# A change to a kernel

A Trainium2 kernel in raw Bass. Each change is traced through the code before it is run; then its result is given, and at the end why.

## The inputs

From the reference program:

~~~python
kernel_name = 'mk_vit_tower_d1_tok_img1024_r4_007efb'
~~~

The reference program's inputs, by name, type and shape:

~~~text
x: float32 [64, 3, 96, 96]
L0_tok_W: float32 [256, 768]
L0_tok_b: float32 [256]
L0_attn_g1: float32 [256]
L0_attn_b1: float32 [256]
L0_attn_Wa: float32 [256, 256]
L0_attn_ba: float32 [256]
L0_attn_Wb: float32 [256, 256]
L0_attn_bb: float32 [256]
L0_attn_Wc: float32 [256, 256]
L0_attn_bc: float32 [256]
L0_attn_g2: float32 [256]
L0_attn_b2: float32 [256]
L0_attn_W1: float32 [256, 1024]
L0_attn_bm1: float32 [1024]
L0_attn_W2: float32 [1024, 256]
L0_attn_bm2: float32 [256]
L0_ffn_w_q: float32 [256, 2048]
L0_ffn_bn_gamma: float32 [2048]
L0_ffn_bn_beta: float32 [2048]
L0_ffn_keys: float32 [8, 64, 2, 128]
L0_ffn_down_embed: float32 [4096, 256]
L0_ffn_up_embed: float32 [4096, 256]
~~~

## The kernel

This version passes the check below. Parts that the changes do not touch are left out, as marked.

~~~python
from contextlib import ExitStack
import numpy as np
import concourse.bass as bass
from concourse import mybir
ALU = mybir.AluOpType
ACT = mybir.ActivationFunctionType
AX_X = mybir.AxisListType.X
F32 = mybir.dt.float32
F16 = mybir.dt.float16
U32 = mybir.dt.uint32
P = 128
IMAGES, SEQ, DIM, PATCH = 64, 36, 256, 768
TOKENS = IMAGES * SEQ
TILES = TOKENS // P
HALVES = 2
BT = 3
BLK = BT * P
BPH = TILES // HALVES // BT
HT = BT * BPH
DC = DIM // P
KC = PATCH // P
HID = 1024
HC = HID // P
HEADS, NKEYS, TOPK = 8, 64, 8
PH = 2 * HEADS
QC = PH * P
PICKS = HEADS * TOPK
EA, EB = 128, 32
GB = 2
GT = GB * P
NBLK = TOKENS // GT
PAIRS = P // 2
# ... lines 33 to 57 stand in the diff
OB = 3
LOOP_CHAIN = 42
TOPK_LINKS, HOT_LINKS = 15, 7
assert OUT_USES % OB == 0
def vit_tower_kernel(nc, t):
    ctx = ExitStack()
    with ctx:
        def sem(name):
            return ctx.enter_context(nc.semaphore(name))
        def sb(name, shape, dt=F32):
            return ctx.enter_context(nc.sbuf_tensor(name, shape, dt))
        ps = ctx.enter_context(nc.psum_tensor("ps", [P, 8, 512], F32))
        down_w = sb("down_w", [P, DC, EB, EA])
# ... lines 71 to 77 stand in the diff
            n = int(np.prod(shape)) // (2 if dt == F16 else 1)
            v = arena[:, at[0]:at[0] + n]
            at[0] += n
            assert at[0] <= ARENA, at[0]
            if dt != F32:
                v = v.bitcast(dt)
            if len(shape) == 2:
                v = v.rearrange("p (a b) -> p a b", a=shape[0])
            elif len(shape) == 3:
                v = v.rearrange("p (a b c) -> p a b c", a=shape[0], b=shape[1])
            elif len(shape) == 4:
                v = v.rearrange("p (a b c d) -> p a b c d", a=shape[0], b=shape[1], c=shape[2])
# ... lines 90 to 107 stand in the diff
        pos_row = carve(DIM)
        mlp_bias = carve(DIM)
        shift = carve(DIM)
        at[0] = 0
        w_q_t = carve(PH, DIM)
        keys_t = carve(PH, NKEYS)
        keys_s = carve(PH, NKEYS)
        assert at[0] <= tail_end
# ... lines 116 to 127 stand in the diff
        sims = carve(PH * NKEYS)
        pair_sums = carve(HEADS, TOPK * TOPK)
        out_row = carve(2, DIM)
        res_row = carve(2, DIM)
        equal = sims[:, 0:PICKS * TOPK].rearrange("p (n j) -> p n j", j=TOPK)
        picked = sims[:, PICKS * TOPK:].rearrange("p (n j) -> p n j", j=TOPK)
        feat2 = sb("feat2", [P, 2, DC, GT])
        w_sim = sb("w_sim", [P, DC, PH * NKEYS])
        sim_bias = sb("sim_bias", [P, PH * NKEYS])
        col_par = sb("col_par", [P, 4, DC])
        gate_bias = sb("gate_bias", [P, 3, DC])
        hid_bias = sb("hid_bias", [P, HC])
        bn_par = sb("bn_par", [P, 2, PH])
# ... lines 141 to 145 left out
        first_col = sb("first_col", [P, HALVES, DC])
        sums = sb("sums", [P, DC, TILES // BT])
        mean_c = sb("mean_c", [P, DC])
        delta = sb("delta", [P, DC])
# ... lines 150 to 181 left out
        def row_slot(j):
            return ps[:, j // 2, (j % 2) * DIM:(j % 2) * DIM + DIM]
        def back_slot(j):
            return ps[:, 2 + j // 2, (j % 2) * DIM:(j % 2) * DIM + DIM]
        def col_slot(c):
            return ps[:, 2 + c, 0:BLK]
# ... lines 188 to 201 stand in the diff
        s_rowf = sem("rows_free")
        s_col = sem("cols_ready")
        s_colf = sem("cols_free")
        s_out = sem("outs_ready")
        s_outf = sem("outs_free")
        s_dve = sem("dve_chain")
        s_pool = sem("pool_chain")
        s_var = sem("variance_ready")
        s_rstd = sem("rstd_ready")
        s_hn = sem("hn_ready")
        s_h2 = sem("h2n_ready")
        s_xn = sem("xn_ready")
        s_base = sem("base_ready")
        s_colsb = sem("cols_in_sbuf")
        s_state = sem("state_ready")
        s_hid = sem("hidden_ready")
        s_first = sem("first_column_ready")
        s_cen = sem("centred_ready")
        s_mom = sem("moments_ready")
        s_sp1 = [sem(f"resid_to_dram{k}") for k in range(BPH)]
        s_sp2 = [sem(f"features_to_dram{k}") for k in range(BPH)]
        s_b = sem("barrier_dve")
        s_bpe = sem("barrier_pe")
        s_bpool = sem("barrier_pool")
        s_bact = sem("barrier_act")
        s_qvf = sem("query_moment_free")
        s_f2 = [sem("features2_in0"), sem("features2_in1")]
        s_res = [sem("resid_in0"), sem("resid_in1")]
        s_sim = sem("sims_ready")
        s_simf = sem("sims_free")
        s_d = sem("down_ready")
        s_a = sem("acts_ready")
# ... lines 234 to 240 left out
        s_gf = sem("spread_free")
        s_o = sem("expert_out_ready")
        s_of = sem("expert_out_free")
        s_st = [sem("stored0"), sem("stored1")]
# ... lines 245 to 263 stand in the diff
            sp.dma_start(w_q_t, t["w_q_t"]).then_inc(s_bar, 16)
            sp.dma_start(keys_t, t["keys_t"]).then_inc(s_bar, 16)
            for k in range(BPH):
                sp.wait_ge(s_sp2[k], 16 * (HALVES + 1))
# ... lines 268 to 274 stand in the diff
                sp.dma_start(res_row[:, r], t["resid"][:, r, :]).then_inc(s_res[r], 16)
            def block2(i, par, last):
                for r in range(2):
                    T = 2 * i + r
                    sp.wait_ge(s_of, T + 3)
                    sp.dma_start(t["out"][:, bass.ds(T, 1) if not isinstance(T, int) else slice(T, T + 1), :],
                                 out_row[:, r:r + 1, :]).then_inc(s_st[r], 16)
                    if not last:
                        sp.dma_start(res_row[:, r:r + 1, :],
                                     t["resid"][:, bass.ds(T + 2, 1) if not isinstance(T, int) else slice(T + 2, T + 3), :]) \
                            .then_inc(s_res[r], 16)
            def load2(i, par):
                sp.wait_ge(s_d, 16 * (i - 1))
                off = i * GT
                sp.dma_start(feat2[:, par], t["feat"][:, :, bass.ds(off, GT) if not isinstance(i, int) else slice(off, off + GT)]) \
                    .then_inc(s_f2[par], 16)
            with sp.Fori(0, NBLK - 3, 2) as i:
                for par in range(2):
                    load2(i + par + 2, par)
                    block2(i + par, par, False)
            load2(NBLK - 1, 0)
            for i in range(NBLK - 3, NBLK):
                block2(i, i % 2, i == NBLK - 1)
            for r in range(2):
                sp.wait_ge(s_st[r], 16 + 16 * NBLK)
        @block.gpsimd
        def _(pool):
            chain = [0]
            def link(ins):
                chain[0] += 1
                ins.then_inc(s_pool, 1)
                pool.wait_ge(s_pool, chain[0])
# ... lines 307 to 312 left out
                      allow_small_or_imprecise_dtypes=True).then_inc(s_const, 1)
            pool.iota(iota_row[:, :], pattern=[[1, EA]], base=0, channel_multiplier=0,
                      allow_small_or_imprecise_dtypes=True).then_inc(s_const, 1)
# ... lines 316 to 355 stand in the diff
                pool.wait_ge(s_ex, T + 1)
                pool.tensor_tensor(exps[:, :], row_exp[:, :], exps_in[:, :], ALU.pow).then_inc(s_e, 1)
            with pool.Fori(0, TILES) as T:
                exps_step(T)
        @block.scalar
        def _(act):
# ... lines 362 to 385 stand in the diff
                            act.wait_ge(s_out, hf * OUT_USES + OUT_USE[kind, k] + n + 1)
# ... lines 387 to 399 stand in the diff
                            ins = nc.scalar.activation(feat[:, k, c, :], col_slot(c), ACT.Copy,
                                                       accum_out=sums[:, c, bass.ds(hf * BPH + k, 1)])
                        ins.then_inc(s_colf, 1)
                        if k == 0:
                            act.wait_ge(s_colf, hf * FREES + FREE_USE[kind, k] + 2)
# ... lines 405 to 426 stand in the diff
            pe.sem_inc(s_colf, 1)
            pe.sem_inc(s_outf, OB)
            pe.wait_ge(s_const, 6)
            pe.wait_ge(s_dve, 1)
            nc.tensor.matmul(moments, zero_w[:, :], zero_w[:, 0:1].to_broadcast([P, 512]),
# ... lines 432 to 504 stand in the diff
                            for c in range(DC):
                                ins = nc.tensor.matmul(moments[:, c * DIM:(c + 1) * DIM],
                                                       centred[:, k, j, c * P:(c + 1) * P],
# ... lines 508 to 518 stand in the diff
                    pe.wait_ge(s_qvf, h - OB + 1)
                for c in range(DC):
# ... lines 521 to 544 stand in the diff
            def sim(i, par, tiles):
                for r in tiles:
                    pe.wait_ge(s_simf, 2 * i + r + 1)
                    for n in range(2):
                        for c in range(DC):
                            ins = nc.tensor.matmul(ps[:, 4 + n, :], feat2[:, par, c, r * P:(r + 1) * P],
# ... lines 551 to 564 stand in the diff
                for m in range(3):
                    ins = nc.tensor.transpose(ps[:, 6, m * P:(m + 1) * P],
                                              picks[:, r, m, :, :].rearrange("p a b -> p (a b)"), ident[:, :])
                ins.then_inc(s_v, 1)
            def spread(i, r):
                for ch in range(PAIRS // 8):
                    if ch % 4 == 0:
                        pe.wait_ge(s_oh, (2 * i + r) * 2 + ch // 4 + 1)
                    pe.wait_ge(s_gf, (2 * i + r) * 8 + ch + 1)
# ... lines 574 to 581 left out
            def up(i, par, r):
                pe.wait_ge(s_gf, (2 * i + r) * 8 + 8 + 2)
                pe.wait_ge(s_of, 2 * i + r + 2)
                for b in range(EB):
# ... lines 586 to 595 stand in the diff
                for par in range(2):
                    i, other = i0 + par, 1 - par
                    pe.wait_ge(s_f2[other], i0 * 8 + (16 if par == 0 else 32))
# ... lines 599 to 616 left out
        def _(dve):
# ... lines 618 to 621 left out
            for k in range(BPH):
                dve.sem_inc(s_sp1[k], 16)
            for r in range(2):
                dve.sem_inc(s_st[r], 16)
# ... lines 626 to 628 left out
            with dve.Fori(0, HALVES) as hf:
# ... lines 630 to 635 left out
                def norm(src, dst, done):
# ... lines 637 to 645 left out
                    dve.wait_ge(s_rstd, hf * (4 * BPH) + n_var[0])
                    for j in range(BT):
                        ins = V.tensor_scalar(dst[:, j, :], src[:, j, :], mv[:, j, 0:1], rstd[:, j:j + 1],
                                              ALU.subtract, ALU.mult)
                    if done is None:
# ... lines 651 to 657 stand in the diff
                            if j == 0:
                                dve.wait_ge(s_sp1[k], hf * 16 + 16)
                            V.tensor_tensor(embed[:, k, j, :], row_slot(j), tok_bias, ALU.add).then_inc(s_rowf, 1)
                        dve.wait_ge(s_rowf, (hf * ROW_USES + ROW_USE[kind, k] + 2) * BT)
                        norm(embed[:, k], resid[:, k], None)
                        norm(resid[:, k], normed[:, k], s_hn)
                    elif kind == "G":
                        dve.wait_ge(s_outf, hf * OUT_USES + OUT_USE[kind, k] + 3 * DC + OB)
# ... lines 666 to 677 left out
                        V.tensor_tensor(state[:, k].rearrange(fl), state[:, k].rearrange(fl), c.rearrange(fl),
                                        ALU.mult).then_inc(s_state, 1)
                    elif kind == "C":
                        dve.wait_ge(s_col, hf * COL_USES + COL_USE[kind, k] + 1)
                        V.tensor_tensor(resid[:, k, 0:2, :], resid[:, k, 0:2, :],
                                        ps[:, 2, :].rearrange("p (j n) -> p j n", j=2), ALU.add).then_inc(s_dve, 1)
                        n_chain[0] += 1
                        V.tensor_tensor(resid[:, k, 2, :], resid[:, k, 2, :], back_slot(2), ALU.add) \
                            .then_inc(s_colf, 1)
                        dve.wait_ge(s_dve, hf * LOOP_CHAIN + 1 + n_chain[0])
                        dve.wait_ge(s_colf, hf * FREES + FREE_USE[kind, k] + 2)
                        norm(resid[:, k], normed[:, k], s_h2)
# ... lines 690 to 699 stand in the diff
            done = [1 + HALVES * LOOP_CHAIN]
            def link(ins):
# ... lines 702 to 704 left out
            dve.wait_ge(s_colf, HALVES * FREES + 1)
            link(V.tensor_reduce(mean_c[:, :], sums[:, :, :], AX_X, ALU.add))
            link(V.tensor_scalar(mean_c[:, :], mean_c[:, :], 1.0 / TOKENS, None, ALU.mult))
            V.tensor_tensor(delta[:, :], mean_c[:, :], first_col[:, 0, :], ALU.subtract).then_inc(s_b, 1)
            dve.wait_ge(s_b, 2)
# ... lines 710 to 723 stand in the diff
                    dve.wait_ge(s_qvf, h)
                V.tensor_tensor_reduce(out=junk, in0=ps[:, 4 + h % OB, 0:DIM], in1=w_q_t[:, h, :], scale=1.0,
                                       scalar=0.0, op0=ALU.mult, op1=ALU.add, accum_out=q_var[:, h:h + 1])
                V.tensor_copy(q_mean[:, h:h + 1], ps[:, 4 + h % OB, DIM:DIM + 1]).then_inc(s_qvf, 1)
# ... lines 728 to 730 left out
            V.tensor_tensor(q_scale[:, :], q_scale[:, :], bn_par[:, 0, :], ALU.mult).then_inc(s_b, 1)
            dve.wait_ge(s_b, 5)
            V.tensor_tensor(keys_s, keys_t, q_scale[:, :].unsqueeze(2).to_broadcast([P, PH, NKEYS]),
                            ALU.mult).then_inc(s_b, 1)
            link(V.tensor_tensor(q_tmp[:, :], q_mean[:, :], q_scale[:, :], ALU.mult))
            V.tensor_tensor(q_shift[:, :], bn_par[:, 1, :], q_tmp[:, :], ALU.subtract).then_inc(s_b, 1)
            dve.wait_ge(s_bact, 2)
            dve.wait_ge(s_bpe, 3)
            for k in range(BPH):
                dve.wait_ge(s_sp1[k], 16 * (HALVES + 1))
                dve.wait_ge(s_sp2[k], 16 * (HALVES + 1))
            dve.wait_ge(s_const, 6)
            V.tensor_copy(iota_a, iota_row[:, :].unsqueeze(2).to_broadcast([P, EA, PCH])).then_inc(s_b, 1)
# ... lines 744 to 746 left out
            def topk(T, lk):
                dve.wait_ge(s_sim, T + 1)
                V.tensor_tensor(sims, ps[:, 4:6, :].rearrange("p a b -> p (a b)"), sim_bias[:, :],
                                ALU.add).then_inc(s_simf, 1)
                dve.wait_ge(s_simf, T + 2)
# ... lines 752 to 766 left out
                V.tensor_tensor(exps_in[:, :].rearrange("p (h k) -> p h k", h=HEADS), score[:, :, :],
                                score[:, :, 0:1].to_broadcast([P, HEADS, TOPK]), ALU.subtract).then_inc(s_ex, 1)
# ... lines 769 to 774 left out
                for src, tab, dst in ((pick_a, 0, key_x), (pick_b, HEADS, key_y)):
                    lk(V.tensor_tensor(equal, iota8[:, :].unsqueeze(1).to_broadcast([P, PICKS, TOPK]),
                                       src[:, :].unsqueeze(2).to_broadcast([P, PICKS, TOPK]), ALU.is_equal))
                    lk(V.tensor_tensor(picked.rearrange("p (h k) j -> p h k j", h=HEADS),
                                       equal.rearrange("p (h k) j -> p h k j", h=HEADS),
# ... lines 780 to 786 stand in the diff
                                       in1=upper[:, :].unsqueeze(1).to_broadcast([P, 2, PICKS]),
                                       op0=ALU.mult, op1=ALU.add)
                V.scalar_tensor_tensor(out=picks[:, r, 1, :, :],
                                       in0=upper[:, :].unsqueeze(1).to_broadcast([P, 2, PICKS]),
# ... lines 791 to 796 stand in the diff
                lk(V.reciprocal(inv_z[:, :], norm_z[:, :]))
                lk(V.tensor_scalar(inv_zs[:, :], inv_z[:, :], W_SCALE, None, ALU.mult))
                for m in range(2):
                    ins = V.tensor_tensor(picks[:, r, 2, m, :].rearrange("p (h k) -> p h k", h=HEADS), e3,
                                          inv_zs[:, :].unsqueeze(2).to_broadcast([P, HEADS, TOPK]), ALU.mult)
                ins.then_inc(s_pk, 1)
            def hots(T, lk):
                dve.wait_ge(s_v, T + 1)
# ... lines 805 to 813 left out
                dve.wait_ge(s_vf, T + 2)
# ... lines 815 to 827 left out
            def products(i, par, r):
                dve.wait_ge(s_a, 16 * i + 16 + 2)
                for ch in range(PAIRS // 8):
                    dve.wait_ge(s_g, (2 * i + r) * 8 + ch + 1)
# ... lines 832 to 840 stand in the diff
                dve.wait_ge(s_res[r], 16 * i + 16)
                dve.wait_ge(s_st[r], 16 * i + 16)
                V.scalar_tensor_tensor(out=out_row[:, r, :], in0=ps[:, 7, r * DIM:(r + 1) * DIM],
                                       scalar=1.0 / W_SCALE, in1=res_row[:, r, :], op0=ALU.mult,
                                       op1=ALU.add).then_inc(s_of, 1)
            def linker(first):
                n = [0]
                def lk(ins):
                    n[0] += 1
                    ins.then_inc(s_dve, 1)
                    dve.wait_ge(s_dve, first + n[0])
                return lk, n
# ... lines 853 to 859 stand in the diff
                lk, n = linker(i0 * (2 * per_tile) + pre)
                for par in range(2):
                    i = i0 + par
# ... lines 863 to 874 stand in the diff
            lk, n = linker(pre + last * 2 * per_tile)
            products(last, 0, 0)
            hots(2 * last + 1, lk)
# ... lines 878 to 880 left out
def kernel(x, L0_tok_W, L0_tok_b, L0_attn_g1, L0_attn_b1, L0_attn_Wa, L0_attn_ba, L0_attn_Wb, L0_attn_bb,
# ... lines 882 to 891 left out
    patches = np.asarray(x).reshape(IMAGES, 3, side, 16, side, 16).transpose(0, 2, 4, 3, 5, 1)
    patches = patches.reshape(TILES // BT, BT, P, KC, P).transpose(0, 4, 1, 3, 2)
# ... lines 894 to 896 left out
    w_q = np.asarray(L0_ffn_w_q)
# ... lines 898 to 920 left out
    t["resid"] = nc.dram_tensor("resid_dram", (P, TILES, DIM), F32, kind="Internal").ap()
# ... lines 922 to 927 left out
~~~

## The check

Each version is built for the chip and then run in the instruction-level simulator with its race detector on. The run must end, and the outputs must be finite and agree with the reference within bounds. A version can fail by a data race, a semaphore race, a deadlock, NaN or inf, wrong values, a read of memory that it has not written, or a refusal by the build. The simulator fills memory that was never written with NaN and refuses most reads of bytes that still belong to an earlier tile. The race detector takes semaphore waits and drains, with what follows from them, as order. Queue order serves between TensorE's matmuls and transposes, except in the row-tile case below; on another engine it does not order a compute instruction's write after an earlier compute instruction's read, whatever the distance. It also counts as data races, when nothing orders them, two engines on one PSUM bank and 32-partition quadrant, reads included; two matmuls from different row tiles of one tiling mode into one bank and quadrant; and two Pool instructions in which different Q7 cores both read or both write the same 16 partitions, the cores being counted from each operand's start partition. A wait on an engine's compute instruction covers its earlier compute instructions. Most reads of SBUF or PSUM bytes last written under another tensor's name are refused, padding included.

## Change 1, to the kernel above

~~~diff
--- before.py
+++ after.py
@@ -33,25 +33,23 @@
 PCH = PAIRS // 2
 W_SCALE = 2.0 ** 15
 EPS = 1e-5
-SCHEDULE = [("Y", 0), ("Y", 1), ("G", 0), ("Y", 2), ("G", 1), ("C", 0), ("G", 2), ("C", 1),
-            ("M", 0), ("C", 2), ("M", 1), ("F", 0), ("M", 2), ("R", 0), ("F", 1), ("R", 1),
-            ("F", 2), ("R", 2)]
-def uses(kinds):
-    order = [s for s in SCHEDULE if s[0] in kinds]
+STEPS = [("Y", 0), ("Y", 1), ("tG", 0), ("Y", 2), ("tG", 1), ("G", 0), ("tG", 2), ("G", 1), ("C", 0),
+         ("G", 2), ("tM", 0), ("C", 1), ("Ma", 0), ("tM", 1), ("C", 2), ("Mb", 0), ("Ma", 1), ("tM", 2),
+         ("Mb", 1), ("tF", 0), ("Ma", 2), ("S", 0), ("R", 0), ("Mb", 2), ("tF", 1), ("R", 1), ("tF", 2),
+         ("R", 2)]
+ROW_STEPS = [("Y", 0), ("Y", 1), ("Y", 2), ("G", 0), ("C", 0), ("G", 1), ("C", 1), ("G", 2), ("C", 2),
+             ("M", 0), ("M", 1), ("M", 2)]
+def numbered(*kinds):
+    order = [s for s in STEPS if s[0] in kinds]
     return {s: n for n, s in enumerate(order)}, len(order)
-ROW_USE = {s: n for n, s in enumerate([s for s in SCHEDULE if s[0] in "YM" or s == ("F", 0)])}
-ROW_USES = len(ROW_USE)
-COL_USE, COL_USES = uses("GCMF")
-FREE_USE = {}
-_n = 0
-for _s in SCHEDULE:
-    FREE_USE[_s] = _n
-    _n += _s[0] in "CF"
-FREES = _n
+ROW_USE, ROW_USES = numbered("Y", "Mb", "S")
+COL_USE, COL_USES = numbered("tG", "tM", "tF", "C")
+COLS_USE, COLS_USES = numbered("tG", "tM")
+FREE_USE, FREES = numbered("tF", "C")
 OUT_USE = {}
 _n = 0
-for _s in SCHEDULE:
-    if _s[0] in "GM":
+for _s in STEPS:
+    if _s[0] in ("G", "Ma"):
         OUT_USE[_s] = _n
         _n += 3 * DC if _s[0] == "G" else HC
 OUT_USES = _n
@@ -71,7 +69,7 @@
         ident = sb("ident", [P, P])
         row_exp = sb("row_exp", [P, PICKS])
         neg_half = sb("neg_half", [P, PH])
-        ARENA = 37376
+        ARENA = 38144
         arena = sb("arena", [P, ARENA])
         at = [0]
         def carve(*shape, dt=F32):
@@ -90,18 +88,20 @@
             return v
         patches = carve(BPH, BT, KC, P)
         tail_end = at[0]
+        w_q = carve(DC, QC)
+        acts_at = at[0]
         w_tok = carve(KC, DIM)
         w_gate = carve(DC, 3, DIM)
         w_mlp1 = carve(DC, HID)
         w_mlp2 = carve(HC, DIM)
-        w_q = carve(DC, QC)
         normed = carve(BPH, BT, DIM)
+        assert at[0] >= acts_at + EB * GT
         resid = carve(BPH, BT, DIM)
+        centred = resid
         embed = carve(BPH, BT, DIM)
-        centred = resid
         state = carve(BPH, DC, BLK)
         gates = carve(3, DC, BLK)
-        cols = carve(DC, BLK)
+        cols = carve(2, DC, BLK)
         feat = carve(BPH, DC, BLK)
         hidden = carve(HC, BLK)
         tok_bias = carve(DIM)
@@ -116,12 +116,13 @@
         cov = state.rearrange("p a b c -> p (a b c)")[:, 0:DC * (DIM + 1)] \
             .rearrange("p (c n) -> p c n", c=DC)
         outer = gates.rearrange("p a b c -> p (a b c)")[:, 0:DC * DIM].rearrange("p (c n) -> p c n", c=DC)
-        junk = cols[:, 0, 0:DIM]
+        junk = cols[:, 0, 0, 0:DIM]
         at[0] = 0
-        acts = carve(2, EB, GT)
-        at_up = at[0]
         up_w = carve(EB, DIM)
         iota_a = carve(EA, PCH, dt=F16)
+        assert at[0] <= acts_at
+        at[0] = acts_at
+        acts = carve(2, EB, GT)
         hot_a = carve(2, EA, PCH, dt=F16)
         hot_b_hi = carve(2, 2 * EB, PCH, dt=F16)
         hot_b_lo = carve(2, 2 * EB, PCH, dt=F16)
@@ -188,14 +189,18 @@
         def out_slot(n):
             return ps[:, 4 + n % OB, 0:BLK]
         moments = ps[:, 7, :]
-        flat4 = ps[:, 0:4, :].rearrange("p a b -> p (a b)")
-        flat45 = ps[:, 4:6, :].rearrange("p a b -> p (a b)")
+        folded = ps[:, 2:6, :].rearrange("p a b -> p (a b)")
+        folded_bias = ps[:, 6:8, :].rearrange("p a b -> p (a b)")
         s_const = sem("const_ready")
         s_par = sem("params_in")
         s_wtok = sem("patch_weights_in")
         s_bar = sem("barrier_tables_in")
         s_tab = sem("down_table_in")
         s_up = sem("up_table_in")
+        s_first_patch = [sem(f"first_patches_in{j}") for j in range(BT)]
+        s_gatew = sem("gate_weights_in")
+        s_mlpw = sem("mlp_weights_in")
+        s_qw = sem("query_weights_in")
         s_patch = [sem(f"patches_in{k}") for k in range(BPH)]
         s_bp = sem("token_bias_ready")
         s_row = sem("rows_ready")
@@ -245,19 +250,29 @@
         block = ctx.enter_context(nc.Block())
         @block.sync
         def _(sp):
-            sp.dma_start(patches[:, 0], t["patches"][0]).then_inc(s_patch[0], 16)
             sp.dma_start(w_tok, t["w_tok"]).then_inc(s_wtok, 16)
+            for j in range(BT):
+                sp.dma_start(patches[:, 0, j], t["patches"][0, :, j]).then_inc(s_first_patch[j], 16)
             sp.dma_start(patches[:, 1], t["patches"][1]).then_inc(s_patch[1], 16)
+            sp.dma_start(w_gate, t["w_gate"]).then_inc(s_gatew, 16)
             sp.dma_start(patches[:, 2], t["patches"][2]).then_inc(s_patch[2], 16)
+            sp.dma_start(w_mlp1, t["w_mlp1"]).then_inc(s_mlpw, 16)
+            sp.dma_start(w_mlp2, t["w_mlp2"]).then_inc(s_mlpw, 16)
+            sp.dma_start(w_q, t["w_q"]).then_inc(s_qw, 16)
+            sp.dma_start(down_w[:, :, :, :], t["down"]).then_inc(s_tab, 16)
             for k in range(BPH):
                 sp.wait_ge(s_row, BT * (ROW_USE["Y", k] + 1))
-                sp.dma_start(patches[:, k], t["patches"][BPH + k]).then_inc(s_patch[k], 16)
+                if k == 0:
+                    for j in range(BT):
+                        sp.dma_start(patches[:, k, j], t["patches"][BPH, :, j]).then_inc(s_first_patch[j], 16)
+                else:
+                    sp.dma_start(patches[:, k], t["patches"][BPH + k]).then_inc(s_patch[k], 16)
             with sp.Fori(0, HALVES) as hf:
                 for k in range(BPH):
                     sp.wait_ge(s_xn, hf * BPH + k + 1)
                     sp.dma_start(t["resid"][:, bass.ds((hf * BPH + k) * BT, BT), :], embed[:, k]) \
                         .then_inc(s_sp1[k], 16)
-                    sp.wait_ge(s_colf, hf * FREES + FREE_USE["F", k] + 2)
+                    sp.wait_ge(s_colf, hf * FREES + FREE_USE["tF", k] + 2)
                     sp.dma_start(t["feat"][:, :, bass.ds((hf * BPH + k) * BLK, BLK)], feat[:, k]) \
                         .then_inc(s_sp2[k], 16)
             sp.wait_ge(s_row, ROW_USES * BT * HALVES)
@@ -268,7 +283,6 @@
                 sp.wait_ge(s_sp1[k], 16 * (HALVES + 1))
             for i in range(2):
                 sp.dma_start(feat2[:, i], t["feat"][:, :, i * GT:(i + 1) * GT]).then_inc(s_f2[i], 16)
-            sp.wait_ge(s_bact, 2)
             sp.wait_ge(s_b, 8)
             sp.dma_start(up_w, t["up"]).then_inc(s_up, 16)
             for r in range(2):
@@ -316,40 +330,42 @@
             link(pool.memset(half32[:, :], float(EB)))
             pool.affine_select(out=half32[:, :], in_=half32[:, :], compare_op=ALU.is_ge, fill=0.0,
                                base=-PAIRS, pattern=[[0, 1]], channel_multiplier=1).then_inc(s_const, 1)
-            pool.dma_start(down_w[:, :, :, :], t["down"]).then_inc(s_tab, 16)
             pool.wait_ge(s_const, 6)
             def rstd_step(n):
                 pool.wait_ge(s_var, n)
                 pool.tensor_tensor(rstd[:, :], var_eps[:, :], neg_half[:, 0:BT], ALU.pow).then_inc(s_rstd, 1)
             with pool.Fori(0, HALVES) as hf:
-                nv = 0
+                nv = [0]
                 per_v = 4 * BPH
-                for kind, k in SCHEDULE:
+                def rstd_next():
+                    nv[0] += 1
+                    rstd_step(hf * per_v + nv[0])
+                def centre(k):
+                    pool.wait_ge(s_xn, hf * BPH + k + 1)
+                    if k == 0:
+                        pool.wait_ge(s_rowf, (hf * ROW_USES + ROW_USE["S", 0] + 2) * BT)
+                    pool.tensor_tensor(centred[:, k], normed[:, k],
+                                       shift.unsqueeze(1).to_broadcast([P, BT, DIM]), ALU.subtract) \
+                        .then_inc(s_cen, 1)
+                for kind, k in ROW_STEPS:
                     if kind == "Y":
-                        for _ in range(2):
-                            nv += 1
-                            rstd_step(hf * per_v + nv)
+                        rstd_next()
+                        rstd_next()
                     elif kind == "C":
-                        nv += 1
-                        rstd_step(hf * per_v + nv)
+                        rstd_next()
                         pool.wait_ge(s_h2, hf * BPH + k + 1)
                         a = resid[:, k]
-                        c1 = hf * BPH + k + 1 + chain[0]
                         pool.tensor_tensor(a, a, embed[:, k], ALU.add).then_inc(s_pool, 1)
-                        pool.wait_ge(s_pool, c1)
+                        pool.wait_ge(s_pool, hf * BPH + k + 1 + chain[0])
                         pool.tensor_tensor(a, a, mlp_bias.unsqueeze(1).to_broadcast([P, BT, DIM]), ALU.add) \
                             .then_inc(s_base, 1)
                     elif kind == "M":
-                        nv += 1
-                        rstd_step(hf * per_v + nv)
-                    elif kind == "F":
-                        pool.wait_ge(s_xn, hf * BPH + k + 1)
-                        if k == 0:
-                            pool.wait_ge(s_rowf, (hf * ROW_USES + ROW_USE[kind, k] + 2) * BT)
-                        pool.tensor_tensor(centred[:, k], normed[:, k],
-                                           shift.unsqueeze(1).to_broadcast([P, BT, DIM]), ALU.subtract) \
-                            .then_inc(s_cen, 1)
-                assert nv == per_v
+                        if k == 2:
+                            centre(0)
+                            centre(1)
+                        rstd_next()
+                centre(2)
+                assert nv[0] == per_v
             pool.wait_ge(s_b, 4)
             pool.tensor_tensor(q_scale[:, :], q_vare[:, :], neg_half[:, :], ALU.pow).then_inc(s_bpool, 1)
             def exps_step(T):
@@ -362,24 +378,24 @@
             loads = [("tok_b", tok_bias), ("pos", pos_row), ("mlp_b2", mlp_bias)]
             for name, dst in loads:
                 act.dma_start(dst, t[name].to_broadcast([P, DIM])).then_inc(s_bp, 16)
-            for name, dst in [("col_par", col_par[:, :, :]), ("w_gate", w_gate), ("gate_b", gate_bias[:, :, :]),
-                              ("w_mlp1", w_mlp1), ("mlp_b1", hid_bias[:, :]), ("w_mlp2", w_mlp2),
-                              ("bn_par", bn_par[:, :, :]), ("w_q", w_q)]:
+            for name, dst in [("col_par", col_par[:, :, :]), ("gate_b", gate_bias[:, :, :]),
+                              ("mlp_b1", hid_bias[:, :]), ("bn_par", bn_par[:, :, :])]:
                 act.dma_start(dst, t[name]).then_inc(s_par, 16)
-            act.wait_ge(s_par, 16 * 8)
+            act.wait_ge(s_par, 16 * 4)
             act.sem_inc(s_state, 1)
             for k in range(BPH):
                 act.sem_inc(s_sp2[k], 16)
             with act.Fori(0, HALVES) as hf:
-                def evac_cols(k, kind, g, b):
-                    act.wait_ge(s_col, hf * COL_USES + COL_USE[kind, k] + 1)
-                    for c in range(DC):
-                        ins = nc.scalar.activation(cols[:, c, :], col_slot(c), ACT.Identity,
-                                                   bias=col_par[:, b, c:c + 1], scale=col_par[:, g, c:c + 1])
-                    ins.then_inc(s_colsb, 1)
-                for kind, k in SCHEDULE:
-                    if kind == "G":
-                        evac_cols(k, kind, 0, 1)
+                for kind, k in STEPS:
+                    if kind in ("tG", "tM"):
+                        g, n = (0, COLS_USE[kind, k]) if kind == "tG" else (2, COLS_USE[kind, k])
+                        act.wait_ge(s_col, hf * COL_USES + COL_USE[kind, k] + 1)
+                        for c in range(DC):
+                            ins = nc.scalar.activation(cols[:, n % 2, c, :], col_slot(c), ACT.Identity,
+                                                       bias=col_par[:, g + 1, c:c + 1],
+                                                       scale=col_par[:, g, c:c + 1])
+                        ins.then_inc(s_colsb, 1)
+                    elif kind == "G":
                         act.wait_ge(s_state, hf * BPH + k + 1)
                         for n in range(3 * DC):
                             g, e = n // DC, n % DC
@@ -387,13 +403,12 @@
                             nc.scalar.activation(gates[:, g, e, :], out_slot(OUT_USE[kind, k] + n),
                                                  ACT.Tanh if g == 1 else ACT.Sigmoid,
                                                  bias=gate_bias[:, g, e:e + 1]).then_inc(s_outf, 1)
-                    elif kind == "M":
-                        evac_cols(k, kind, 2, 3)
+                    elif kind == "Ma":
                         for n in range(HC):
                             act.wait_ge(s_out, hf * OUT_USES + OUT_USE[kind, k] + n + 1)
                             nc.scalar.activation(hidden[:, n, :], out_slot(OUT_USE[kind, k] + n), ACT.Gelu,
                                                  bias=hid_bias[:, n:n + 1]).then_inc(s_outf, 1)
-                    elif kind == "F":
+                    elif kind == "tF":
                         act.wait_ge(s_col, hf * COL_USES + COL_USE[kind, k] + 1)
                         act.wait_ge(s_sp2[k], hf * 16 + 16)
                         for c in range(DC):
@@ -405,22 +420,24 @@
                             nc.scalar.activation(first_col[:, bass.ds(hf, 1), :],
                                                  feat[:, 0, :, 0:1].rearrange("p c o -> p o c"),
                                                  ACT.Copy).then_inc(s_first, 1)
-                            act.wait_ge(s_row, (hf * ROW_USES + ROW_USE[kind, 0] + 1) * BT)
-                            nc.scalar.activation(shift, row_slot(0), ACT.Copy).then_inc(s_rowf, BT)
-            act.wait_ge(s_bpe, 3)
-            nc.scalar.activation(w_sim[:, :, :].rearrange("p c n -> p (c n)"), flat4, ACT.Copy).then_inc(s_bact, 1)
-            nc.scalar.activation(sim_bias[:, :], flat45, ACT.Copy).then_inc(s_bact, 1)
+                    elif kind == "S":
+                        act.wait_ge(s_row, (hf * ROW_USES + ROW_USE[kind, 0] + 1) * BT)
+                        nc.scalar.activation(shift, row_slot(0), ACT.Copy).then_inc(s_rowf, BT)
             def gelus(i, par):
                 for q in range(EB // 2):
                     act.wait_ge(s_d, 16 * i + q + 1)
                     nc.scalar.activation(acts[:, par, 2 * q:2 * q + 2, :],
                                          ps[:, q % 2, :].rearrange("p (b n) -> p b n", b=2),
                                          ACT.Gelu_apprx_tanh).then_inc(s_a, 1)
+            act.wait_ge(s_cen, HALVES * BPH)
+            gelus(0, 0)
+            act.wait_ge(s_bpe, 3)
+            nc.scalar.activation(w_sim[:, :, :].rearrange("p c n -> p (c n)"), folded, ACT.Copy).then_inc(s_bact, 1)
+            nc.scalar.activation(sim_bias[:, :], folded_bias, ACT.Copy).then_inc(s_bact, 1)
             act.wait_ge(s_b, 8)
-            with act.Fori(0, NBLK - 1, 2) as i:
+            with act.Fori(1, NBLK, 2) as i:
                 for par in range(2):
-                    gelus(i + par, par)
-            gelus(NBLK - 1, (NBLK - 1) % 2)
+                    gelus(i + par, 1 - par)
         @block.tensor
         def _(pe):
             pe.sem_inc(s_rowf, BT)
@@ -432,73 +449,82 @@
                              start=True, stop=False, skip_group_check=True)
             pe.wait_ge(s_wtok, 16)
             with pe.Fori(0, HALVES) as hf:
-                def turn(src, k, kind, ready, count):
-                    pe.wait_ge(ready, count)
-                    pe.wait_ge(s_colf, hf * FREES + FREE_USE[kind, k] + 1)
+                def cols_free(step):
+                    order = [x for x in STEPS if x in COL_USE]
+                    before = order[order.index(step) - 1]
+                    if before in COLS_USE:
+                        pe.wait_ge(s_colsb, hf * COLS_USES + COLS_USE[before] + 1)
+                    elif step == order[0]:
+                        pe.wait_ge(s_colf, hf * FREES + 1)
+                    else:
+                        pe.wait_ge(s_colf, hf * FREES + FREE_USE[before] + 2)
+                def turn(src, kind, k, ready):
+                    pe.wait_ge(ready, hf * BPH + k + 1)
+                    cols_free((kind, k))
                     for c in range(DC):
                         for j in range(BT):
                             ins = nc.tensor.transpose(col_slot(c)[:, j * P:(j + 1) * P],
                                                       src[:, k, j, c * P:(c + 1) * P], ident[:, :])
                     ins.then_inc(s_col, 1)
-                def cols_sb(kind, k):
-                    order = [s for s in SCHEDULE if s[0] in "GM"]
-                    return hf * (2 * BPH) + order.index((kind, k)) + 1
-                for kind, k in SCHEDULE:
+                def rows_free(kind, k, j):
+                    pe.wait_ge(s_rowf, (hf * ROW_USES + ROW_USE[kind, k]) * BT + max(j + 1, 2))
+                for kind, k in STEPS:
                     if kind == "Y":
-                        pe.wait_ge(s_patch[k], (hf + 1) * 16)
+                        if k:
+                            pe.wait_ge(s_patch[k], (hf + 1) * 16)
                         for j in range(BT):
-                            pe.wait_ge(s_rowf, (hf * ROW_USES + ROW_USE[kind, k]) * BT + max(j + 1, 2))
+                            if k == 0:
+                                pe.wait_ge(s_first_patch[j], (hf + 1) * 16)
+                            rows_free(kind, k, j)
                             for c in range(KC):
                                 ins = nc.tensor.matmul(row_slot(j), patches[:, k, j, c, :], w_tok[:, c, :],
                                                        start=(c == 0), stop=(c == KC - 1))
                             ins.then_inc(s_row, 1)
-                    elif kind == "G":
-                        pe.wait_ge(s_par, 16 * 8)
-                        turn(normed, k, kind, s_hn, hf * BPH + k + 1)
-                        pe.wait_ge(s_colsb, cols_sb(kind, k))
-                        for n in range(3 * DC):
-                            g, e = n // DC, n % DC
+                    elif kind == "tG":
+                        turn(normed, kind, k, s_hn)
+                    elif kind == "tM":
+                        turn(normed, kind, k, s_h2)
+                    elif kind == "tF":
+                        turn(normed, kind, k, s_xn)
+                    elif kind in ("G", "Ma"):
+                        if kind == "G":
+                            pe.wait_ge(s_gatew, 16)
+                        else:
+                            pe.wait_ge(s_mlpw, 32)
+                        n_c = COLS_USE["t" + kind[0], k]
+                        pe.wait_ge(s_colsb, hf * COLS_USES + n_c + 1)
+                        for n in range(3 * DC if kind == "G" else HC):
                             pe.wait_ge(s_outf, hf * OUT_USES + OUT_USE[kind, k] + n + 1)
                             for c in range(DC):
-                                ins = nc.tensor.matmul(out_slot(OUT_USE[kind, k] + n),
-                                                       w_gate[:, c, g, e * P:(e + 1) * P], cols[:, c, :],
+                                w = w_gate[:, c, n // DC, (n % DC) * P:(n % DC + 1) * P] if kind == "G" \
+                                    else w_mlp1[:, c, n * P:(n + 1) * P]
+                                ins = nc.tensor.matmul(out_slot(OUT_USE[kind, k] + n), w, cols[:, n_c % 2, c, :],
                                                        start=(c == 0), stop=(c == DC - 1))
                             ins.then_inc(s_out, 1)
                     elif kind == "C":
                         pe.wait_ge(s_state, hf * BPH + k + 2)
-                        pe.wait_ge(s_colf, hf * FREES + FREE_USE[kind, k] + 1)
+                        cols_free((kind, k))
                         for j in range(BT):
                             for c in range(DC):
                                 ins = nc.tensor.transpose(back_slot(j)[:, c * P:(c + 1) * P],
                                                           state[:, k, c, j * P:(j + 1) * P], ident[:, :])
                         ins.then_inc(s_col, 1)
-                    elif kind == "M":
-                        turn(normed, k, kind, s_h2, hf * BPH + k + 1)
-                        pe.wait_ge(s_colsb, cols_sb(kind, k))
-                        for n in range(HC):
-                            pe.wait_ge(s_outf, hf * OUT_USES + OUT_USE[kind, k] + n + 1)
-                            for c in range(DC):
-                                ins = nc.tensor.matmul(out_slot(OUT_USE[kind, k] + n),
-                                                       w_mlp1[:, c, n * P:(n + 1) * P], cols[:, c, :],
-                                                       start=(c == 0), stop=(c == DC - 1))
-                            ins.then_inc(s_out, 1)
-                        pe.wait_ge(s_outf, hf * OUT_USES + OUT_USE[kind, k] + HC + OB)
+                    elif kind == "Mb":
+                        pe.wait_ge(s_outf, hf * OUT_USES + OUT_USE["Ma", k] + HC + OB)
                         for j in range(BT):
-                            pe.wait_ge(s_rowf, (hf * ROW_USES + ROW_USE[kind, k]) * BT + max(j + 1, 2))
+                            rows_free(kind, k, j)
                             for n in range(HC):
                                 ins = nc.tensor.matmul(row_slot(j), hidden[:, n, j * P:(j + 1) * P],
                                                        w_mlp2[:, n, :], start=(n == 0), stop=(n == HC - 1))
                             ins.then_inc(s_row, 1)
-                    elif kind == "F":
-                        turn(normed, k, kind, s_xn, hf * BPH + k + 1)
-                        if k == 0:
-                            pe.wait_ge(s_first, hf + 1)
-                            pe.wait_ge(s_rowf, (hf * ROW_USES + ROW_USE[kind, k] + 1) * BT)
-                            for c in range(DC):
-                                ins = nc.tensor.matmul(row_slot(0)[:, c * P:(c + 1) * P],
-                                                       first_col[:, 0, c:c + 1].to_broadcast([P, P]),
-                                                       ident[:, :], start=True, stop=True)
-                            ins.then_inc(s_row, BT)
+                    elif kind == "S":
+                        pe.wait_ge(s_first, hf + 1)
+                        rows_free(kind, k, BT - 1)
+                        for c in range(DC):
+                            ins = nc.tensor.matmul(row_slot(0)[:, c * P:(c + 1) * P],
+                                                   first_col[:, 0, c:c + 1].to_broadcast([P, P]),
+                                                   ident[:, :], start=True, stop=True)
+                        ins.then_inc(s_row, BT)
                     elif kind == "R":
                         pe.wait_ge(s_cen, hf * BPH + k + 1)
                         for j in range(BT):
@@ -508,11 +534,25 @@
                                                        centred[:, k, j, :], start=False, stop=False,
                                                        skip_group_check=True)
                         ins.then_inc(s_mom, 1)
+            def down(i, par, quarter):
+                for q in range(4 * quarter, 4 * quarter + 4):
+                    pe.wait_ge(s_a, 16 * i + q + 1)
+                    for b in range(2):
+                        for c in range(DC):
+                            ins = nc.tensor.matmul(ps[:, q % 2, b * GT:(b + 1) * GT], down_w[:, c, 2 * q + b, :],
+                                                   feat2[:, par, c, :], start=(c == 0), stop=(c == DC - 1))
+                    ins.then_inc(s_d, 1)
+            pe.sem_inc(s_a, 2)
+            pe.wait_ge(s_tab, 16)
+            pe.wait_ge(s_rowf, (HALVES * ROW_USES + 1) * BT)
             pe.wait_ge(s_b, 2)
             for c in range(DC):
-                ins = nc.tensor.matmul(row_slot(0)[:, c * P:(c + 1) * P], delta[:, c:c + 1].to_broadcast([P, P]),
+                ins = nc.tensor.matmul(back_slot(0)[:, c * P:(c + 1) * P], delta[:, c:c + 1].to_broadcast([P, P]),
                                        ident[:, :], start=True, stop=True)
             ins.then_inc(s_bpe, 1)
+            pe.wait_ge(s_f2[0], 16)
+            down(0, 0, 0)
+            pe.wait_ge(s_qw, 16)
             pe.wait_ge(s_b, 3)
             for h in range(PH):
                 if h >= OB:
@@ -521,24 +561,24 @@
                     ins = nc.tensor.matmul(ps[:, 4 + h % OB, 0:DIM + 1], w_q[:, c, h * P:(h + 1) * P],
                                            cov[:, c, :], start=(c == 0), stop=(c == DC - 1))
                 ins.then_inc(s_mom, 1)
+            for q in range(1, 4):
+                down(0, 0, q)
             pe.wait_ge(s_b, 6)
             pe.wait_ge(s_bar, 32)
             for c in range(DC):
                 for h in range(PH):
                     o = c * PH * NKEYS + h * NKEYS
-                    ins = nc.tensor.matmul(flat4[:, o:o + NKEYS], w_q_t[:, h, c * P:(c + 1) * P],
+                    ins = nc.tensor.matmul(folded[:, o:o + NKEYS], w_q_t[:, h, c * P:(c + 1) * P],
                                            keys_s[:, h, :], start=True, stop=True)
             ins.then_inc(s_bpe, 1)
             pe.wait_ge(s_b, 7)
             for h in range(PH):
-                ins = nc.tensor.matmul(flat45[:, h * NKEYS:(h + 1) * NKEYS],
+                ins = nc.tensor.matmul(folded_bias[:, h * NKEYS:(h + 1) * NKEYS],
                                        q_shift[:, h:h + 1].to_broadcast([P, P]), keys_t[:, h, :],
                                        start=True, stop=True)
             ins.then_inc(s_bpe, 1)
             pe.wait_ge(s_bact, 2)
-            pe.wait_ge(s_tab, 16)
             pe.sem_inc(s_simf, 1)
-            pe.sem_inc(s_a, 2)
             pe.sem_inc(s_vf, 1)
             pe.sem_inc(s_gf, 2)
             pe.sem_inc(s_of, 2)
@@ -551,14 +591,6 @@
                                                    w_sim[:, c, n * 512:(n + 1) * 512],
                                                    start=(c == 0), stop=(c == DC - 1))
                     ins.then_inc(s_sim, 1)
-            def down(i, par, quarter):
-                for q in range(4 * quarter, 4 * quarter + 4):
-                    pe.wait_ge(s_a, 16 * i + q + 1)
-                    for b in range(2):
-                        for c in range(DC):
-                            ins = nc.tensor.matmul(ps[:, q % 2, b * GT:(b + 1) * GT], down_w[:, c, 2 * q + b, :],
-                                                   feat2[:, par, c, :], start=(c == 0), stop=(c == DC - 1))
-                    ins.then_inc(s_d, 1)
             def turn_picks(i, r):
                 pe.wait_ge(s_pk, 2 * i + r + 1)
                 pe.wait_ge(s_vf, 2 * i + r + 1)
@@ -586,10 +618,7 @@
                     ins = nc.tensor.matmul(ps[:, 7, r * DIM:(r + 1) * DIM], acts[:, par, b, r * P:(r + 1) * P],
                                            up_w[:, b, :], start=(b == 0), stop=(b == EB - 1))
                 ins.then_inc(s_o, 1)
-            pe.wait_ge(s_f2[0], 16)
             sim(0, 0, [0, 1])
-            for q in range(4):
-                down(0, 0, q)
             turn_picks(0, 0)
             pe.wait_ge(s_up, 16)
             with pe.Fori(0, NBLK - 1, 2) as i0:
@@ -651,7 +680,7 @@
                         link(ins)
                     else:
                         ins.then_inc(done, 1)
-                for kind, k in SCHEDULE:
+                for kind, k in ROW_STEPS:
                     if kind == "Y":
                         for j in range(BT):
                             dve.wait_ge(s_row, (hf * ROW_USES + ROW_USE[kind, k]) * BT + max(j + 1, 2))
@@ -690,10 +719,10 @@
                     elif kind == "M":
                         dve.wait_ge(s_base, hf * BPH + k + 1)
                         for j in range(BT):
-                            dve.wait_ge(s_row, (hf * ROW_USES + ROW_USE[kind, k]) * BT + max(j + 1, 2))
+                            dve.wait_ge(s_row, (hf * ROW_USES + ROW_USE["Mb", k]) * BT + max(j + 1, 2))
                             V.tensor_tensor(embed[:, k, j, :], row_slot(j), resid[:, k, j, :], ALU.add) \
                                 .then_inc(s_rowf, 1)
-                        dve.wait_ge(s_rowf, (hf * ROW_USES + ROW_USE[kind, k] + 2) * BT)
+                        dve.wait_ge(s_rowf, (hf * ROW_USES + ROW_USE["Mb", k] + 2) * BT)
                         norm(embed[:, k], normed[:, k], s_xn)
                 assert n_chain[0] == LOOP_CHAIN, n_chain[0]
                 assert n_var[0] == 4 * BPH
@@ -710,14 +739,14 @@
             dve.wait_ge(s_bpe, 1)
             dve.wait_ge(s_mom, HALVES * BPH)
             for c in range(DC):
-                ins = V.tensor_scalar(outer[:, c, :], row_slot(0), delta[:, c:c + 1], None, ALU.mult)
+                ins = V.tensor_scalar(outer[:, c, :], back_slot(0), delta[:, c:c + 1], None, ALU.mult)
             link(ins)
             link(V.tensor_copy(cov[:, :, DIM], mean_c[:, :]))
             V.scalar_tensor_tensor(out=cov[:, :, 0:DIM], in0=moments.rearrange("p (c n) -> p c n", c=DC),
                                    scalar=1.0 / TOKENS, in1=outer, op0=ALU.mult, op1=ALU.subtract) \
                 .then_inc(s_b, 1)
             dve.wait_ge(s_bar, 32)
-            dve.wait_ge(s_par, 16 * 8)
+            dve.wait_ge(s_par, 16 * 4)
             for h in range(PH):
                 dve.wait_ge(s_mom, HALVES * BPH + h + 1)
                 if h:
@@ -780,7 +809,7 @@
                                        top_f[:, tab:tab + HEADS, :].unsqueeze(2)
                                        .to_broadcast([P, HEADS, TOPK, TOPK]), ALU.mult))
                     lk(V.tensor_reduce(dst[:, :], picked, AX_X, ALU.add))
-            def pick_rows(T, r, lk):
+            def experts(r, lk):
                 lk(V.tensor_scalar(upper[:, :], key_y[:, :], float(EB), None, ALU.is_ge))
                 V.scalar_tensor_tensor(out=picks[:, r, 0, :, :],
                                        in0=key_x[:, :].unsqueeze(1).to_broadcast([P, 2, PICKS]), scalar=2.0,
@@ -791,6 +820,7 @@
                                        scalar=-float(EB),
                                        in1=key_y[:, :].unsqueeze(1).to_broadcast([P, 2, PICKS]),
                                        op0=ALU.mult, op1=ALU.add)
+            def weights(T, r, lk):
                 dve.wait_ge(s_e, T + 1)
                 e3 = exps[:, :].rearrange("p (h k) -> p h k", h=HEADS)
                 lk(V.tensor_reduce(norm_z[:, :], e3, AX_X, ALU.add))
@@ -832,9 +862,7 @@
                     a = acts[:, par, :, r * P:(r + 1) * P].rearrange("p b (m t) -> p m b t", m=2)[
                         :, :, :, ch * 8:(ch + 1) * 8]
                     g = ps[:, 2 + ch % 2, :].rearrange("p (t m b) -> p m b t", m=2, b=EB)
-                    for m in range(2):
-                        ins = V.tensor_tensor(a[:, m], a[:, m], g[:, m], ALU.mult)
-                    ins.then_inc(s_gf, 1)
+                    V.tensor_tensor(a, a, g, ALU.mult).then_inc(s_gf, 1)
             def final(i, r):
                 T = 2 * i + r
                 dve.wait_ge(s_o, T + 1)
@@ -853,7 +881,8 @@
             lk, n = linker(start_chain)
             for r in range(2):
                 topk(r, lk)
-                pick_rows(r, r, lk)
+                experts(r, lk)
+                weights(r, r, lk)
             hots(0, lk)
             pre = start_chain + n[0]
             with dve.Fori(0, NBLK - 1, 2) as i0:
@@ -863,12 +892,14 @@
                     products(i, par, 0)
                     hots(2 * i + 1, lk)
                     topk(2 * i + 2, lk)
-                    pick_rows(2 * i + 2, 0, lk)
+                    experts(0, lk)
                     products(i, par, 1)
                     final(i, 0)
+                    weights(2 * i + 2, 0, lk)
                     topk(2 * i + 3, lk)
-                    pick_rows(2 * i + 3, 1, lk)
+                    experts(1, lk)
                     hots(2 * i + 2, lk)
+                    weights(2 * i + 3, 1, lk)
                     final(i, 1)
                 assert n[0] == 4 * per_tile, (n[0], per_tile)
             last = NBLK - 1
~~~

### Trace

1. The diff, in order.
 - The schedule splits into `STEPS` (PE, ACT) and `ROW_STEPS` (DVE, Pool), with renumbered use counts.
 - ARENA grows by 768 floats. `w_q` moves ahead of `w_tok`, `acts` moves to `acts_at`, `cols` gets two buffers.
 - Folded tables move from banks 0-3 and 4-5 to banks 2-5 and 6-7.
 - New semaphores serve the weight and first-patch loads; SP takes over the weight loads and `down_w`. SP's `s_bact` wait before `up_w` goes.
 - Pool gets `centre`; ACT gets `tG`/`tM`/`tF`/`S` and an early `gelus(0, 0)`.
 - PE gets `cols_free` and `rows_free`. `down(0, 0, ...)` moves ahead of the folding, so ahead of `sim(0, 0, [0, 1])`. The delta broadcast moves to bank 2.
 - DVE splits `pick_rows` into `experts` and `weights`, and `products` uses one instruction.

2. Column slots, banks 2-3. The uses run tG0, tG1, tG2, C0, tM0, C1, tM1, C2, tM2, tF0, tF1, tF2. tG1 waits `s_colsb` 1, C0 waits 3, tM0 waits `s_colf` 0+2=2, and tF0 waits for tM2's evacuation. In half 1, tG0 waits `s_colf` 6+1=7, which is the initial 1 plus six frees. Each use waits for the one before it, so this closes.

3. `cols[:, n % 2]`: does ACT overwrite a buffer PE still reads? n=2 (tG2) reuses G0's buffer, and ACT has evacuated all of G0 through `s_out` first. n=3 reuses G1's, n=4 G2's, n=5 Ma0's; each reader's evacuation is earlier in ACT's order. Six uses per half keep the parity. Closed.

4. Rows: the uses are Y0-Y2 = 0-2, Mb0 = 3, Mb1 = 4, S = 5, Mb2 = 6. S waits `s_rowf` 15+3=18, meaning all earlier frees. Mb2 at j=0 waits 18+2=20, which needs ACT's +3 from S, reaching 21. `centre(0)` waits (5+2)*3=21. R0 needs `centre(0)` and Mb2 follows R0. Pool runs `centre(0)` and `centre(1)` before Mb2's rstd, and their inputs come from Mb0, Mb1 and S, all earlier on PE. No cycle there.

5. Other order: `hidden` is rewritten by Ma1 only after PE's Mb0, since Ma1's matmuls follow it. ACT's G1 needs `s_state` 2 from DVE's G0, and DVE's C0 needs PE's C0, which follows G1's matmuls; that also moves forward. The new loads each have a wait: `s_first_patch[j]` `(hf + 1) * 16`, `s_gatew` 16, `s_mlpw` 32, `s_qw` 16, `s_tab` 16; and `s_par` 64 is for the four DMAs left on ACT.

6. Arena: patches 6912, `w_q` to 11008, so `acts_at` = 11008. `up_w` 8192 plus `iota_a` 2048 ends at 10240. `acts[0]` takes 8192 floats over the weights (7168) and the first 1024 floats of `normed`. Could `gelus(0, 0)` overwrite live `normed[1]`? ACT waits `s_cen` 6, and its own tF1 evacuation waited `s_col` for the transposes. PE's last weight reads precede the `s_row` that leads to `s_cen`. Closed. `acts[1]` ends exactly after `state` and is written only after `s_b` 8. The SBUF total cannot be formed from the printed lines; growth is 3 KiB.

7. PSUM at the barrier: `down(0)` uses banks 0-1 after `s_rowf` (14+1)*3=45, so the row slots are free. The delta broadcast in bank 2 follows `s_b` 2, and DVE waited `s_colf` 13 before that. Folding into banks 2-5 follows `s_b` 6, after DVE's query reads and `outer`. Banks 6-7 follow `s_b` 7, after the moments read. ACT reads them after `s_bpe` 3 and PE goes on after `s_bact` 2. The early `s_a` +2 lets q=0,1 run, and then each q waits for a gelu that ACT can reach. Closed.

8. `up_w` without SP's `s_bact` wait: `s_b` 8 is incremented by the iota copy, and DVE waits `s_bact` 2 and `s_bpe` 3 before it. The old readers of that region are finished.

9. `weights` after `final(i, 0)`: `s_pk` still rises in tile order, and `exps` is read before the next `topk` raises `s_ex`. PE's loop body is left out, so the place of its `turn_picks` against `up` cannot be checked.

10. `feat2[:, 0]`: who reads block 0, and what holds back its overwrite? Readers on PE are `down(0, 0, q)` and `sim(0, 0, [0, 1])`. The overwriter is SP's first loop call, `load2(2, 0)`, with `sp.wait_ge(s_d, 16 * (i - 1))` = 16, then a DMA into `feat2[:, par]`, par 0. Before the change `sim(0, 0, [0, 1])` stood ahead of the four `down` quarters, so `s_d` = 16 covered sim's reads too. Now all sixteen `s_d` increments come from `down(0, 0, 0)` and `for q in range(1, 4)`, while `sim(0, 0, [0, 1])` comes after the folding and `pe.wait_ge(s_bact, 2)`. So `s_d` 16 says nothing of sim.

11. Does another SP wait cover it? SP's last wait before the loop is `sp.wait_ge(s_b, 8)`. That count comes from DVE's iota copy, whose waits reach `s_bpe` 3 and `s_bact` 2. The third `s_bpe` increment is on the bias folding, which PE issues before `sim`. After it SP issues `up_w` and two `res_row` loads without waiting for them, then `load2`. Nothing SP has waited for by then, in the printed lines, is incremented by `sim` or follows from it. Sim of tile 1 also waits `s_simf` 2, DVE's first `topk` add, which comes after the iota copy, so it is later still. The DMA write of block 2 and the PE reads of block 0 are unordered. The semaphore that `load2(2, 0)` waits for, `s_d`, no longer includes these readers.

12. Second load of the first trip: `load2(3, 1)` waits `s_d` 32, raised by down of block 1 in the unprinted loop. The fault in the first trip does not depend on it.

13. Forecast: the pair in steps 10-11 exists on every schedule, because no semaphore joins `sim(0)` to `load2(2, 0)`. The possible loop-order stall in step 9 is only unverified. A data race on `feat2[:, 0]` is expected first.

Verdict before the run: it fails with a data race (chance of passing: 5 in 100).

### Result

The version failed with a data race.

~~~text
RaceCondition: Single-core race (core 0)
WRITE(feat2) without proper synchronization with prior op READ(feat2) which is PE instruction #754, but this WRITE is only synchronized with PE instructions through #751. The current op is SDMA packets on HWDGE queue of SP (qSPDynamicHW) engines 0,1,2,3,4,5,6,7,8,9,10,11,12,13,14,15 (#35 on engine 0).
Prior Instruction I-1660 :  PE Matmult out=[dt.float32@ps_set+2560:[[4096, 128], [1, 512]]] in=[dt.float32@w_sim_set+512:[[2048, 128], [1, 512]], dt.float32@feat2_set:[[1024, 128], [1, 128]]] start_tensor_calc=True stop_tensor_calc=False tile_size=(128, 128) tile_position=(0, 0) 
Current Instruction I-167 :  SP DMACopy out=[dt.float32@feat2_set:[[1024, 128], [256, 2], [1, 256]], R64[SP_bcreg0_lo:SP_bcreg0_hi]] in=[dt.float32@feat_dram_set:R[SP_tmp_165][[2304, 256], [1, 1], [1, 256]], R64[SP_bcreg0_lo:SP_bcreg0_hi]] queue=qSPDynamicHW mode=Copy oob_is_err=True cce_op=AluOpType.bypass single_packet=False ant_dge_precooked=False  update:S[features2_in0]+=16
~~~

## Trying a fix

Steps 10 and 11 found this. The READ, PE #754, is `sim` at r=0, n=1, c=0 (`ps_set+2560` is bank 5); the WRITE is `load2(2, 0)`, ordered only through PE #751. SP needs both tiles' completion: `s_sim` 2 before the loop.

~~~diff
--- before.py
+++ after.py
@@ -303,4 +303,5 @@
                 sp.dma_start(feat2[:, par], t["feat"][:, :, bass.ds(off, GT) if not isinstance(i, int) else slice(off, off + GT)]) \
                     .then_inc(s_f2[par], 16)
+            sp.wait_ge(s_sim, 2)
             with sp.Fori(0, NBLK - 3, 2) as i:
                 for par in range(2):
~~~

`s_sim` rises once per tile, on its last matmul, so 2 covers every `sim(0, 0, [0, 1])` read. Tile 1 needs only `topk(0)`'s `s_simf` increment, and block 1, `up_w` and `res_row` are issued before the new wait, so no cycle appears. Later loads keep their `s_d` waits. The main risk is a hidden fault in the left-out loop body, such as the `weights` order of step 9. Chance of passing: 85 in 100.

The patched version passed the check.

The run confirms that no other fault stood behind this one in the simulator; the patched version was not run on a chip. The patch cures the fault: `load2(2, 0)` now starts after both tiles' `sim` reads, and both tiles do read that buffer. It gives up only the overlap of that one load with `sim(0, 0, [0, 1])`; the early `down` quarters and the rest of the change stay.

## Why change 1 failed

The rule comes from the check above: a wait on an engine's compute instruction covers its earlier compute instructions, not later ones. Before the change, `sim` preceded `down` on PE, so the `s_d` wait protected these reads.

A chip can be harmed (not run): `s_d` 16 can already stand when SP passes `s_b` 8, while tile 1's `sim` still waits for DVE's first `topk` add.

The trace in hindsight. The forecast was right, and steps 10 and 11 decided it. Recounted, these numbers hold: `s_colf` 7 and 13, `s_rowf` 18, 20, 21 and 45, `acts_at` 11008, and `acts` ending at 27392, which is the end of `state`.

Steps 9 and 12 rested on PE's left-out loop body. The possible stall in step 9 is on lines that the patched version keeps, and its run ended, which settles that doubt in the simulator. Its pass also shows that the check asked for no further change for `load2(3, 1)` in step 12.

To carry over. When one reader of a refilled buffer is moved ahead of another on the same engine, recheck each refill's wait: a semaphore raised by the reader that now comes first no longer covers the reader that now comes last.
